# A change to a kernel

A Trainium2 kernel in raw Bass. Each change is traced through the code before it is run; then its result is given, and at the end why.

## The inputs

From the reference program:

~~~python
kernel_name = 'mk_gnn_resnorm_d1_gnn_r8_02b777'
_drawn_inputs = setup_inputs
def setup_inputs(seed: int=0):
    np.random.seed(seed)
    _w = jnp.asarray
    def _rec_inputs():
        import jax
        import jax.numpy as jnp
        _gk = jax.random.key(seed)
        x = -0.000202 + 1 * jax.random.normal(jax.random.fold_in(_gk, 1), (12500, 128), jnp.float32)
        src = jax.random.randint(jax.random.fold_in(_gk, 2), (400000,), 0, 12500, jnp.int32)
        dst = jnp.minimum((12500 * jax.random.uniform(jax.random.fold_in(_gk, 3), (400000,)) ** 2.0).astype(jnp.int32), 99999)
        _o = jnp.argsort(dst, stable=True)
        src = src[_o]
        dst = dst[_o]
        return (x, src, dst)
    x, src, dst = _rec_inputs()
    def _L0_gnn_setup():
        import jax, jax.numpy as jnp
        import numpy as np
        N_NODES = 6250
        N_EDGES = 100000
        D_MODEL = 128
        N_HEAD = 8
        key = jax.random.key(seed)
        k1, k2, k3, k4, k5 = jax.random.split(key, 5)
        scale = 1.0 / np.sqrt(D_MODEL)
        return {'embeds': jax.random.normal(k1, (N_NODES, D_MODEL), dtype=jnp.float32), 'edge_index': jax.random.randint(k2, (2, N_EDGES), 0, N_NODES, dtype=jnp.int64), 'qTrans': jax.random.normal(k3, (D_MODEL, D_MODEL), dtype=jnp.float32) * scale, 'kTrans': jax.random.normal(k4, (D_MODEL, D_MODEL), dtype=jnp.float32) * scale, 'vTrans': jax.random.normal(k5, (D_MODEL, D_MODEL), dtype=jnp.float32) * scale, 'ln_scale': jnp.ones((D_MODEL,), dtype=jnp.float32), 'ln_bias': jnp.zeros((D_MODEL,), dtype=jnp.float32)}
    _L0_gnn_all = _L0_gnn_setup()
    _L0_gnn_in = {k: v for k, v in _L0_gnn_all.items() if k in ('qTrans', 'kTrans', 'vTrans', 'ln_scale', 'ln_bias')}
    del _L0_gnn_all
    return {'x': x, 'src': src, 'dst': dst, 'L0_gnn_qTrans': _L0_gnn_in['qTrans'], 'L0_gnn_kTrans': _L0_gnn_in['kTrans'], 'L0_gnn_vTrans': _L0_gnn_in['vTrans'], 'L0_gnn_ln_scale': _L0_gnn_in['ln_scale'], 'L0_gnn_ln_bias': _L0_gnn_in['ln_bias']}
def setup_inputs(seed=0):
    import zlib
    import numpy as np
    out = dict(_drawn_inputs(seed))
    spreads = {'L0_gnn_ln_scale': (1.0, 0.2), 'L0_gnn_ln_bias': (0.0, 0.1)}
    factors = {}
    for name, (base, spread) in spreads.items():
        noise = np.random.default_rng([zlib.crc32(name.encode()), seed]).standard_normal(out[name].shape)
        drawn = base * np.exp(spread * noise) if base else spread * noise
        out[name] = jnp.asarray(drawn.astype(out[name].dtype))
    for name, factor in factors.items():
        out[name] = (out[name] * factor).astype(out[name].dtype)
    return out
~~~

## The kernel

This version passes the check below. Parts that the changes do not touch are left out, as marked.

~~~python
import concourse.bass as bass
from concourse import mybir
from contextlib import ExitStack
P = 128
NODES, EDGES, D, H = 12500, 400000, 128, 8
HD = D // H
NB = -(-NODES // P)
TAIL = NODES - (NB - 1) * P
ROW = 4096
LOG_ROW, LOG_P = 12, 7
FULL_ROWS = EDGES // ROW
REST = EDGES - FULL_ROWS * ROW
FILLED = FULL_ROWS // 32 * 32
SENT_ROW = FULL_ROWS + 1
BPR = 4
SENT_COLS = BPR * P
PADB = BPR * (P - SENT_ROW)
assert PADB >= NB and P * ROW >= EDGES
LOC_SHIFT, BLK_SHIFT = 14, 22
KEY_BASE = 1 << 29
SENT_BIT = 1 << LOC_SHIFT
NO_BLOCK = P - 1
G = 4
FULL = (EDGES + NB * (P - 1)) // P
TILES = -(-FULL // G) * G
QUADS = TILES // G
ITERS = -(-QUADS // 4)
WD = D + H
KV = 2 * D
ORDER = [0, 4, 1, 5, 2, 6, 3, 7]
CH = 512
XC = 7
NCH = NB // XC
assert NCH * XC == NB
def flat(t, part_elems, off, dims, rows=P):
    dims = [d for d in dims if d[1] > 1] or [[1, 1]]
    return bass.AP(t, off, [[part_elems, rows]] + dims)
def bcast(v):
    return bass.AP(v.tensor, v.offset, [[0, P], [1, D]])
def build(nc, x, src, dst, wq, wk, wv, ln_scale, ln_bias, out):
    f32, bf16, i32 = mybir.dt.float32, mybir.dt.bfloat16, mybir.dt.int32
    ALU, ACT, AX = mybir.AluOpType, mybir.ActivationFunctionType, mybir.AxisListType
    ET = mybir.EngineType
    ctx = ExitStack()
    with ctx:
        def sb(name, shape, dt):
            return ctx.enter_context(nc.sbuf_tensor(name, shape, dt))
        def sem(name):
            return ctx.enter_context(nc.semaphore(name))
        kv_dram = nc.dram_tensor("kv_rows", [NB * P, KV], f32, kind="Internal").ap()
        q_nodes = sb("q_nodes", [P, NB * D], f32)
        acc = sb("acc", [P, NB * WD], f32)
        keys = sb("keys", [P, 2 * ROW], f32)
# ... lines 54 to 59 left out
        onehotT = sb("onehotT", [P, 2, G * P], f32)
# ... lines 61 to 74 left out
        last_step = sb("last_step", [P, 1], f32)
        small_i = sb("small_i", [P, 2], i32)
        src_in = acc[:, 0:ROW].bitcast(i32)
        dst_in = acc[:, ROW:2 * ROW].bitcast(i32)
        E2 = EDGES // P
        src_cnt = acc[:, 2 * ROW:2 * ROW + E2].bitcast(i32)
        junk = acc[:, 2 * ROW + E2:2 * ROW + E2 + (E2 + 1) // 2].bitcast(bf16)
        assert 2 * ROW + E2 + (E2 + 1) // 2 <= NB * WD
        xs = kv[:, :, :, :].rearrange("p a b c -> p (a b c)")[:, 0:2 * XC * D].rearrange("p (s b d) -> p s b d", s=2, b=XC)
        kv_out_buf = wgt[:, :, :, :].rearrange("p a b c -> p (a b c)")[:, 0:2 * KV].rearrange("p (s c) -> p s c", s=2)
        cnt = onehot32[:, 1, 0:NB + 1]
        thr = onehot32[:, 1, P:P + NB + 1]
        mask = onehot[:, :, :].rearrange("p a b -> p (a b)").bitcast(f32)[:, 0:BPR * PADB].rearrange("p (i b) -> p i b", i=BPR)
        cnt_f = prod[:, 0:P]
        cnt_i = prod[:, P:2 * P].bitcast(i32)
        pad = onehot32[:, 1, 2 * P:2 * P + PADB]
        padsel = onehotT[:, :, :].rearrange("p a b -> p (a b)")[:, 0:BPR * PADB].rearrange("p (i b) -> p i b", i=BPR)
        cut = att[:, 0, 0:BPR]
        cut_raw = att[:, 0, BPR:2 * BPR]
        kv_flat = kv[:, :, :, :].rearrange("p a b c -> p (a b c)")
        blk_parts = [blk_pack[:, :]] + [v[0:1, 0:QUADS] for v in (
            onehot32[:, :, :].rearrange("p a b -> p (a b)").bitcast(i32),
            onehotT[:, :, :].rearrange("p a b -> p (a b)").bitcast(i32),
            wgt[:, :, :, :].rearrange("p a b c -> p (a b c)").bitcast(i32))]
        assert QUADS <= 2 * G * P
        s_rank = kv_flat[:, 2 * XC * D:2 * XC * D + 2 * SENT_COLS]
        s_val = kv_flat[:, 2 * XC * D + 2 * SENT_COLS:2 * XC * D + 4 * SENT_COLS]
        s_step = onehot32[:, :, :].rearrange("p a b -> p (a b)")
        assert 2 * XC * D + 4 * SENT_COLS <= 4 * G * KV and 2 * SENT_COLS <= 2 * G * P
        psum = ctx.enter_context(nc.psum_tensor("psum", [P, 8 * CH], f32))
        def bank(n):
            return psum[:, n * CH:(n + 1) * CH]
        consts = sem("consts")
        const_v = sem("const_v")
        fill = sem("fill")
        src_in_s, dst_in_s, cnt_in_s = sem("src_loaded"), sem("dst_loaded"), sem("cnt_loaded")
        w_in, tail_in = sem("w_loaded"), sem("x_tail_loaded")
        x_in = [sem("x_loaded_0"), sem("x_loaded_1")]
        settled_p, settled_v = sem("settled_pool"), sem("settled_dve")
        chain_v = sem("dve_step")
        chain_p = sem("pool_step")
        counted, totals = sem("counted"), sem("totals")
        cuts_ready, sents_ready, sents_in = sem("cuts_ready"), sem("sents_ready"), sem("sents_in")
# ... lines 118 to 121 left out
        decoded = sem("decoded")
# ... lines 123 to 127 left out
        xf_in = [sem(f"x_again_{n}") for n in range(4)]
        sc_in = sem("scale_loaded")
        stored = [sem(f"out_stored_{n}") for n in range(4)]
        chain_1, chain_2 = sem("first_norm_step"), sem("second_norm_step")
        var1, std1, coef1, norm1, res2, var2, std2, coef2, norm2 = (sem(n) for n in (
            "var1", "std1", "coef1", "norm1", "res2", "var2", "std2", "coef2", "norm2"))
        block = ctx.enter_context(nc.Block())
        def side(buf):
            return buf * ROW
        NTR = 2 * LOG_P + 1
        def plan():
            steps = [("rows", k, j) for k in range(1, LOG_ROW + 1) for j in range(k - 1, -1, -1)]
            n = 0
            for k in range(LOG_ROW + 1, LOG_ROW + LOG_P + 1):
                steps.append(("flip", n, k))
                steps += [("cols", k, j) for j in range(k - 1, LOG_ROW - 1, -1)]
                steps.append(("flip", n + 1, k))
                least = LOG_P if k == LOG_ROW + LOG_P else 0
                steps += [("rows", k, j) for j in range(LOG_ROW - 1, least - 1, -1)]
                n += 2
            steps.append(("flip", n, 0))
            return steps
        PLAN = plan()
        def buffers():
            at, found = 0, []
            for kind, _, _ in PLAN:
                found.append(at)
                at = 1 - at
            return found + [at]
        BUF = buffers()
        FLIPS = [(s, PLAN[s][1], PLAN[s][2]) for s in range(len(PLAN)) if PLAN[s][0] == "flip"]
        assert len(FLIPS) == NTR
        CUTS_AT = PLAN.index(("rows", LOG_ROW, 8))
        SENTS_AT = PLAN.index(("rows", LOG_ROW, 1))
        SENT_BUF = BUF[SENTS_AT + 1]
        END = BUF[-1]
        IDX = 1 - END
        tiles_i = keys[:, side(END):side(END) + TILES].bitcast(i32)
        idx_i = keys[:, side(IDX):side(IDX) + TILES].bitcast(i32)
        def quad_columns(q):
            both = keys[:, :].bitcast(i32).rearrange("p (two c) -> p two c", two=2)
            return both[:, :, bass.ds(q * G, G)]
        FIRST_IS_IDX = IDX == 0
        R_IDX, R_LOC = (0, 1) if FIRST_IS_IDX else (1, 0)
        def seg(j, t):
            return bank(4 + 2 * (j % 2) + t // 2)[:, (t % 2) * WD:(t % 2 + 1) * WD]
        CLAMPED = "each packed block is the minimum of itself and NB - 1, taken on the chip"
        def has(q):
            return not isinstance(q, int) or q < QUADS
        def packed_blocks(engine, first_quad, n):
            return nc.values_load_multi_w_load_instructions(blk_pack[0:1, bass.ds(first_quad, n)], engines=(engine,),
                                                            min_val=0, max_val=(1 << G * LOG_P) - 1,
                                                            skip_runtime_bounds_check_because=CLAMPED)[1]
        def places(packed, width):
            fields = [(packed >> (LOG_P * t)) & (P - 1) if t < G - 1 else packed >> (LOG_P * t) for t in range(G)]
            return [nc.snap(nc.s_assert_within(f, 0, NB - 1, skip_runtime_bounds_check_because=CLAMPED) * width)
                    for f in fields]
        FIN = NCH
        SLOT = ROW // 2
        def res(u):
            return keys[:, u * SLOT:u * SLOT + XC * D].rearrange("p (b d) -> p b d", b=XC)
        def res_b(u):
            return keys[:, u * SLOT + XC * D:u * SLOT + 2 * XC * D].rearrange("p (b d) -> p b d", b=XC)
        STAT = 21
        assert 2 * XC * D + XC * STAT <= SLOT
        def stat(u):
            return keys[:, u * SLOT + 2 * XC * D:u * SLOT + 2 * XC * D + XC * STAT].rearrange("p (b s) -> p b s", b=XC)
        xs4 = kv_flat[:, 0:4 * XC * D].rearrange("p (s b d) -> p s b d", s=4, b=XC)
        scale_bc = prod[:, 0:D]
        bias_bc = prod[:, D:2 * D]
        @block.sync
        def _(sp):
            even = FULL_ROWS // 16 * 16
            assert even <= FILLED
            for t, into, done in ((src, src_in, src_in_s), (dst, dst_in, dst_in_s)):
                sp.dma_start(into[0:even, :], t[0:even * ROW].rearrange("(p c) -> p c", c=ROW)).then_inc(done, 16)
            sp.wait_ge(fill, 2)
            for t, into, done in ((src, src_in, src_in_s), (dst, dst_in, dst_in_s)):
                sp.dma_start(into[even:FULL_ROWS, :], t[even * ROW:FULL_ROWS * ROW].rearrange("(p c) -> p c", c=ROW)).then_inc(done, 16)
                sp.dma_start(into[FULL_ROWS:FULL_ROWS + 1, 0:REST], t[FULL_ROWS * ROW:EDGES].rearrange("(p c) -> p c", p=1)).then_inc(done, 16)
            sp.dma_start(src_cnt, src.rearrange("(p c) -> p c", p=P)).then_inc(cnt_in_s, 16)
            for n, w in enumerate((wq, wk, wv)):
                sp.dma_start(w_all[:, n * D:(n + 1) * D], w).then_inc(w_in, 16)
            sp.wait_ge(consts, 1)
            sp.dma_start(x_tail[0:TAIL, :], x[(NB - 1) * P:NODES, :]).then_inc(tail_in, 16)
            def load_x(c, nblocks, into, slot, done):
                rows = x[bass.ds(c * XC * P, nblocks * P), :]
                sp.dma_start(into[:, slot, 0:nblocks, :], rows.rearrange("(b p) d -> p b d", p=P)).then_inc(done, 16)
            load_x(0, XC, xs, 0, x_in[0])
            load_x(1, XC, xs, 1, x_in[1])
            def prep(i, last, before_last):
                for u in range(2 * XC):
                    b = i * (2 * XC) + u
                    sp.wait_ge(qkv_sb, b + 1)
                    sp.dma_start(kv_dram[bass.ds(b * P, P), :], kv_out_buf[:, u % 2, :]).then_inc(kv_out[u % 2], 16)
                    if u % XC == XC - 1 and not last:
                        c = 2 * i + (2 if u < XC else 3)
                        sp.wait_ge(xt_psum, b + 1)
                        n = XC - 1 if before_last and u >= XC else XC
                        load_x(c, n, xs, u // XC, x_in[u // XC])
# ... lines 228 to 235 left out
            prep(NCH // 2 - 1, True, False)
            sp.wait_ge(w_done, QUADS)
            sp.dma_start(scale_bc, bcast(ln_scale)).then_inc(sc_in, 16)
            sp.dma_start(bias_bc, bcast(ln_bias)).then_inc(sc_in, 16)
            def load_again(c, u, full, old):
                if old:
                    sp.wait_ge(res2, c - 3)
                rows = XC if full else XC - 1
                load_x(c, rows, xs4, u, xf_in[u])
                if not full:
                    sp.dma_start(xs4[0:TAIL, u, XC - 1, :], x[(NB - 1) * P:NODES, :]).then_inc(xf_in[u], 16)
            def store(c, u, full):
                sp.wait_ge(norm2, c + 1)
                rows = XC if full else XC - 1
                to = out[bass.ds(c * XC * P, rows * P), :]
                sp.dma_start(to.rearrange("(b p) d -> p b d", p=P), res(u)[:, 0:rows, :]).then_inc(stored[u], 16)
                if not full:
                    sp.dma_start(out[(NB - 1) * P:NODES, :], res(u)[0:TAIL, XC - 1, :]).then_inc(stored[u], 16)
            for c in range(4):
                load_again(c, c, True, False)
# ... lines 256 to 263 left out
            for u in range(4):
                sp.wait_ge(stored[u], 16 * len(range(u, FIN, 4)) + (16 if (FIN - 1) % 4 == u else 0))
        @block.gpsimd
        def _(pool):
            steps = [0]
            def link(ins):
                steps[0] += 1
                ins.then_inc(chain_p, 1)
                pool.wait_ge(chain_p, steps[0])
            pool.memset(x_tail[:, :], 0.0).then_inc(consts, 1)
            pool.wait_ge(consts, 1)
# ... lines 275 to 298 left out
            def settle():
                pool.sem_inc(settled_p, 1)
# ... lines 301 to 320 left out
            link(pool.tensor_scalar(rank.bitcast(i32), val, float(1 << BLK_SHIFT), float(KEY_BASE + SENT_BIT), ALU.mult, ALU.add))
            pool.tensor_scalar(val, rank, sign[lo:P, 0:1], None, ALU.mult).then_inc(sents_ready, 1)
            pool.wait_ge(sents_ready, 1)
            pool.memset(acc[:, :], 0.0).then_inc(acc_zero, 1)
            pool.wait_ge(acc_zero, 1)
            base = steps[0]
            for s in range(2):
                pool.wait_ge(kv_out[s], 16 * (NB // 2))
            def gather(i, first):
                for j in range(4):
                    q = i * 4 + j
                    if not has(q):
                        break
                    pool.wait_ge(ring_ready, q + 1)
                    if not first:
                        pool.wait_ge(w_done, q - 3)
                    settle()
                    for t in range(G):
                        pool.indirect_dma_start(kv[:, j, t, :], None, kv_dram,
                                                bass.IndirectOffsetOnAxis(ap=ring[:, j, R_IDX, t:t + 1], axis=0)
                                                ).then_inc(gathered[j], 16)
            gather(0, True)
            with pool.Fori(1, ITERS - 1) as i:
                gather(i, False)
            gather(ITERS - 1, False)
            pool.wait_ge(sc_in, 32)
            def bc(v, n=XC):
                return v.unsqueeze(1).to_broadcast([P, n, D])
            def final(i, slots):
                for u in range(slots):
                    c = 4 * i + u
                    n = c * 2 + total_split
                    pool.wait_ge(norm1, c + 1)
                    pool.tensor_tensor(res_b(u), res_b(u), bc(scale_bc), ALU.mult).then_inc(chain_p, 1)
                    pool.wait_ge(chain_p, n + 1)
                    pool.tensor_tensor(res_b(u), res_b(u), bc(bias_bc), ALU.add).then_inc(chain_p, 1)
                    pool.wait_ge(chain_p, n + 2)
                    pool.tensor_tensor(res_b(u), res_b(u), xs4[:, u, :, :], ALU.add).then_inc(res2, 1)
            total_split = base
            with pool.Fori(0, FIN // 4) as i:
                final(i, 4)
            final(FIN // 4, FIN % 4)
        @block.scalar
        def _(act):
            act.wait_ge(chain_p, POOL_CONSTS)
            act.wait_ge(cnt_in_s, 16)
            def count(t):
                act.activation(junk[:, 0:E2], src_cnt, ACT.Sign, bias=thr[:, bass.ds(t, 1)], scale=1.0,
                               accum_out=cnt[:, bass.ds(t, 1)]).then_inc(counted, 1)
                act.wait_ge(counted, t)
            with act.Fori(0, (NB - 1) // 12) as i:
# ... lines 372 to 375 left out
            def pair(g, u, first):
                b0 = g * (2 * XC) + 2 * u
                for h in range(2):
                    act.wait_ge(xt_psum, b0 + h + 1)
                    if not first:
                        act.wait_ge(proj, b0 + h - 1)
                    act.activation(xT[:, h, :], bank(h)[:, 0:P], ACT.Copy).then_inc(xt_sb, 1)
                for h in range(2):
                    act.wait_ge(proj, b0 + h + 1)
                    act.activation(q_nodes[:, bass.ds(b0 * D + h * D, D)], bank(2 + h)[:, 0:D], ACT.Copy).then_inc(q_stored, 1)
                    if not first:
                        act.wait_ge(kv_out[h], (u + g * XC) * 16)
                    act.activation(kv_out_buf[:, h, :], bank(2 + h)[:, D:3 * D], ACT.Copy).then_inc(qkv_sb, 1)
            def project(g):
                if g == 0:
                    pair(0, 0, True)
                with act.Fori(1 if g == 0 else 0, XC) as u:
                    pair(g, u, False)
            for s, n, k in FLIPS:
# ... lines 395 to 398 left out
                for pos, c in enumerate(ORDER):
# ... lines 400 to 404 left out
                    else:
                        signed = into_rows and k < LOG_ROW + LOG_P
                        sc = sign[:, k - LOG_ROW:k - LOG_ROW + 1] if signed else 1.0
                        act.activation(keys[:, to + c * CH:to + (c + 1) * CH], bank(pos), ACT.Copy, scale=sc).then_inc(c_moved, 1)
                if n % 2 == 1:
                    project(n // 2)
            act.wait_ge(decoded, 1)
            def copy_ring(q, j, gathers):
                if gathers is not None:
                    act.wait_ge(gathered[j], gathers)
                    act.wait_ge(oh_ready, q - 3)
                act.activation(ring[:, j, :, :], quad_columns(q), ACT.Copy).then_inc(ring_ready, 1)
            def expand(q, j, first2):
                act.wait_ge(oh_ready, q + 1)
                if not first2:
                    act.wait_ge(seg_ready, q - 1)
                act.activation(onehot32[:, j % 2, :], onehot[:, j % 4, :], ACT.Copy).then_inc(oh32_ready, 1)
            def exps(q, j, first2):
                act.wait_ge(att_done, q + 1)
                if not first2:
                    act.wait_ge(seg_ready, q - 1)
                a = att[:, j % 2, :].rearrange("p (g h) -> p g h", g=G)
                act.activation(wgt[:, j % 2, :, D:WD], a, ACT.Exp).then_inc(exp_ready, 1)
            def move_T(q, j, first2):
                act.wait_ge(t_ready, q + 1)
                if not first2:
                    act.wait_ge(q_ready, q - 1)
                act.activation(onehotT[:, j % 2, :], bank(j % 2)[:, 0:CH // 2].bitcast(bf16), ACT.Copy).then_inc(ohT_ready, 1)
            for q in range(4):
                copy_ring(q, q, None)
            act.wait_ge(decoded, 2)
            for q in range(3):
                move_T(q, q, q < 2)
            exps(0, 0, True)
            def steps(i, first):
                for j in range(4):
                    s = i * 4 + j
                    if has(s + 4):
                        copy_ring(s + 4, j, i * (16 * G) + 16 * G)
                    if has(s):
                        expand(s, j, first and j < 2)
                    if has(s + 1):
                        exps(s + 1, j + 1, first and j == 0)
                    if has(s + 3):
                        move_T(s + 3, j + 3, False)
            steps(0, True)
            with act.Fori(1, ITERS - 2) as i:
                steps(i, False)
            steps(ITERS - 2, False)
            steps(ITERS - 1, False)
            def root(u, o, var, std, c):
                act.wait_ge(var, c + 1)
                act.activation(stat(u)[:, :, o + 2], stat(u)[:, :, o + 1], ACT.Sqrt).then_inc(std, 1)
            def normalise(u, o, coef, norm, c, a, b):
                act.wait_ge(coef, c + 1)
                for k in range(XC):
                    ins = act.activation(b[:, k, :], a[:, k, :], ACT.Identity, scale=stat(u)[:, k, o + 3:o + 4],
                                         bias=stat(u)[:, k, o + 4:o + 5])
                ins.then_inc(norm, 1)
            def final(i, slots, old, new):
                for u in range(slots):
                    c, v = 4 * i + u, (u + 2) % 4
                    if new:
                        root(u, 6, var1, std1, c)
                    if old or u >= 2:
                        root(v, 16, var2, std2, c - 2)
                    if new:
                        normalise(u, 6, coef1, norm1, c, res(u), res_b(u))
                    if old or u >= 2:
                        normalise(v, 16, coef2, norm2, c - 2, res_b(v), res(v))
            final(0, 4, False, True)
            with act.Fori(1, FIN // 4) as i:
                final(i, 4, True, True)
            final(FIN // 4, 2, True, True)
            for c in (FIN, FIN + 1):
                v = (c - 2) % 4
                root(v, 16, var2, std2, c - 2)
                normalise(v, 16, coef2, norm2, c - 2, res_b(v), res(v))
        @block.tensor
        def _(pe):
            pe.wait_ge(consts, 3)
            pe.wait_ge(counted, NB - 1)
            pe.matmul(bank(4)[:, 0:NB + 1], ones[:, :], cnt, start=True, stop=True).then_inc(totals, 1)
            pe.wait_ge(w_in, 48)
            pe.wait_ge(tail_in, 16)
            def pair(g, u, first, last):
# ... lines 491 to 497 left out
                for h in range(2):
                    pe.wait_ge(xt_sb, b0 + h + 1)
                    if not first:
                        pe.wait_ge(qkv_sb, b0 + h - 1)
                    pe.matmul(bank(2 + h)[:, 0:3 * D], xT[:, h, :], w_all[:, :], start=True, stop=True).then_inc(proj, 1)
            def project(g):
                pe.wait_ge(x_in[0], 16 * g + 16)
                pe.wait_ge(x_in[1], 16 * g + 16)
                for u in range(XC):
                    pair(g, u, g + u == 0, g == NCH // 2 - 1 and u == XC - 1)
                pe.wait_ge(qkv_sb, (g + 1) * 2 * XC)
            for s, n, k in FLIPS:
                at = side(BUF[s])
                for pos, c in enumerate(ORDER):
                    pe.wait_ge(c_sorted, 8 * n + pos + 1)
                    if n:
                        pe.wait_ge(c_moved, 8 * (n - 1) + pos + 1)
                    for g in range(CH // P):
                        o = c * CH + g * P
                        ins = pe.transpose(bank(pos)[:, g * P:(g + 1) * P], keys[:, at + o:at + o + P], ident[:, :])
                    ins.then_inc(c_flipped, 1)
                if n % 2 == 1:
                    pe.wait_ge(c_moved, 8 * (n + 1))
                    project(n // 2)
            pe.wait_ge(c_moved, 8 * NTR)
            pe.wait_ge(q_stored, NB)
            pe.wait_ge(decoded, 3)
            def transposes(q, j, first2):
                pe.wait_ge(oh_ready, q + 1)
                if not first2:
                    pe.wait_ge(ohT_ready, q - 1)
                for t in range(G):
                    ins = pe.transpose(bank(j % 2)[:, t * P // 2:(t + 1) * P // 2].bitcast(bf16),
                                       onehot[:, j % 4, t * P:(t + 1) * P], ident16[:, :])
                ins.then_inc(t_ready, 1)
            def gather_q(q, j, packed, first2):
                at = places(packed, D)
                pe.wait_ge(ohT_ready, q + 1)
                if not first2:
                    pe.wait_ge(att_done, q - 1)
                for t in range(G):
                    ins = pe.matmul(bank(2 + j % 2)[:, t * D:(t + 1) * D], onehotT[:, j % 2, t * P:(t + 1) * P],
                                    q_nodes[:, bass.ds(at[t], D)], start=True, stop=True)
                ins.then_inc(q_ready, 1)
            def segment_sum(q, j, first2):
                pe.wait_ge(w_done, q + 1)
                pe.wait_ge(oh32_ready, q + 1)
                if not first2:
                    pe.wait_ge(acc_done, (q - 1) * G)
                for t in range(G):
                    ins = pe.matmul(seg(j, t), onehot32[:, j % 2, t * P:(t + 1) * P], wgt[:, j % 2, t, :], start=True, stop=True)
                ins.then_inc(seg_ready, 1)
            early = packed_blocks(ET.PE, 0, 2)
            for q in range(3):
                transposes(q, q, q < 2)
                if q < 2:
                    gather_q(q, q, early[q], True)
            def steps(i, first):
                n = sum(has(i * 4 + 2 + j) for j in range(4))
                if n:
                    later = packed_blocks(ET.PE, i * 4 + 2, n)
                for j in range(4):
                    s = i * 4 + j
                    if has(s + 2):
                        gather_q(s + 2, j + 2, later[j], False)
                    if has(s + 3):
                        transposes(s + 3, j + 3, False)
                    if has(s - 1) and not (first and j == 0):
                        segment_sum(s - 1, j + 3, first and j <= 2)
            steps(0, True)
            with pe.Fori(1, ITERS - 2) as i:
                steps(i, False)
            steps(ITERS - 2, False)
            steps(ITERS - 1, False)
            if QUADS % 4 == 0:
                segment_sum(QUADS - 1, 3, False)
        @block.vector
        def _(dve):
            steps_v = [0]
            def link(ins):
                steps_v[0] += 1
                ins.then_inc(chain_v, 1)
                dve.wait_ge(chain_v, steps_v[0])
            dve.memset(src_in[FILLED:P, :], NO_BLOCK * P).then_inc(fill, 1)
            dve.memset(dst_in[FILLED:P, :], SENT_BIT).then_inc(fill, 1)
            dve.wait_ge(chain_p, 1)
            for m in range(LOG_P):
                link(dve.tensor_scalar(sign_i[:, m:m + 1], part_no[:, :], m, 1, ALU.logical_shift_right, ALU.bitwise_and))
            dve.tensor_scalar(sign[:, :], sign_i[:, :], -2.0, 1.0, ALU.mult, ALU.add).then_inc(const_v, 1)
            dve.wait_ge(const_v, 1)
            link(dve.tensor_scalar(key_const[:, :], part_no[:, :], 31, KEY_BASE, ALU.logical_shift_left, ALU.bitwise_or))
# ... lines 589 to 593 left out
            link(dve.tensor_tensor(first, other, dst_in, ALU.bitwise_or))
            def exchange(to, at, k, j, negated=False, c=None, rows=P):
                o = 0 if c is None else c * CH
                n = ROW if c is None else CH
# ... lines 598 to 627 left out
            def exchange_halves(to, at, c):
                a, b = (keys[:, at + h + c * CH:at + h + (c + 1) * CH] for h in (0, ROW // 2))
                dve.tensor_tensor(keys[:, to + c * CH:to + (c + 1) * CH], a, b, ALU.min)
                return dve.tensor_tensor(keys[:, to + ROW // 2 + c * CH:to + ROW // 2 + (c + 1) * CH], a, b, ALU.max)
# ... lines 632 to 684 left out
            def decode(lo, hi, n):
                for t in range(G):
                    dve.tensor_scalar(blk_parts[t][:, lo:hi], by_quad[:, t, lo:hi], BLK_SHIFT, P - 1, ALU.logical_shift_right, ALU.bitwise_and)
                cols = slice(lo * G, hi * G)
                link(dve.tensor_scalar(idx_i[:, cols], tiles_i[:, cols], (1 << LOC_SHIFT) - 1, None, ALU.bitwise_and))
                dve.tensor_scalar(tiles_i[:, cols], tiles_i[:, cols], LOC_SHIFT, 2 * P - 1, ALU.logical_shift_right,
                                  ALU.bitwise_and).then_inc(decoded, 1)
                dve.wait_ge(decoded, n)
            for n in range(2):
                dve.wait_ge(kv_out[n], 16 * (NB // 2))
            decode(0, 4, 1)
            decode(4, QUADS, 2)
            def onehots(q, j, first):
                dve.wait_ge(ring_ready, q + 1)
                if not first:
                    dve.wait_ge(t_ready, q - 3)
                    dve.wait_ge(oh32_ready, q - 3)
                oh = onehot[:, j % 4, :].rearrange("p (g n) -> p g n", g=G)
                dve.tensor_tensor(oh, iota16[:, :].unsqueeze(1).to_broadcast([P, G, P]),
                                  ring[:, j % 4, R_LOC, :].unsqueeze(2).to_broadcast([P, G, P]), ALU.is_equal
                                  ).then_inc(oh_ready, 1)
            def products(q, j, arrived):
                dve.wait_ge(gathered[j % 4], arrived)
                dve.wait_ge(q_ready, q + 1)
                p = prod[:, :].rearrange("p (g d) -> p g d", g=G)
                ps = bank(2 + j % 2).rearrange("p (g d) -> p g d", g=G)
                dve.tensor_tensor(p, kv[:, j % 4, :, 0:D], ps, ALU.mult).then_inc(chain_v, 1)
            def reduce_heads(q, j):
                dve.wait_ge(chain_v, base_v + 2 * q + 1)
                dve.tensor_reduce(att[:, j % 2, :], prod[:, :].rearrange("p (gh e) -> p gh e", e=HD), AX.X, ALU.add
                                  ).then_inc(chain_v, 1)
            def clip(q, j):
                dve.wait_ge(chain_v, base_v + 2 * q + 2)
                dve.tensor_scalar(att[:, j % 2, :], att[:, j % 2, :], -10.0, 10.0, ALU.max, ALU.min).then_inc(att_done, 1)
            def weight(q, j):
                dve.wait_ge(exp_ready, q + 1)
                w = wgt[:, j % 2, :, 0:D].rearrange("p g (h e) -> p g h e", h=H)
                v = kv[:, j % 4, :, D:KV].rearrange("p g (h e) -> p g h e", h=H)
                e = wgt[:, j % 2, :, D:WD].unsqueeze(3).to_broadcast([P, G, H, HD])
                dve.tensor_tensor(w, v, e, ALU.mult).then_inc(w_done, 1)
            def accumulate(q, j, t, at, first):
                if t == 0:
                    dve.wait_ge(seg_ready, q + 1)
                if not (first and t == 0):
                    dve.wait_ge(acc_done, q * G + t)
                a = acc[:, bass.ds(at[t], WD)]
                dve.tensor_tensor(a, a, seg(j, t), ALU.add).then_inc(acc_done, 1)
            for q in range(3):
                onehots(q, q, True)
            for t in range(G):
                part = blk_parts[t]
                link(dve.tensor_scalar(part, part, float(NB - 1), None, ALU.min))
                if t:
                    link(dve.tensor_scalar(part, part, LOG_P * t, None, ALU.logical_shift_left))
                    ins = dve.tensor_tensor(blk_parts[0], blk_parts[0], part, ALU.bitwise_or)
                    if t < G - 1:
                        link(ins)
            ins.then_inc(decoded, 1)
            dve.wait_ge(decoded, 3)
            base_v = steps_v[0]
            dve.wait_ge(acc_zero, 1)
            products(0, 0, 16 * G)
            reduce_heads(0, 0)
            clip(0, 0)
            def steps(i, first):
                for j in range(4):
                    s = i * 4 + j
                    old = has(s - 2) and not (first and j < 2)
                    new = has(s + 1)
                    if has(s - 1) and not (first and j == 0):
                        weight(s - 1, j + 3)
                    if has(s + 3):
                        onehots(s + 3, j + 3, first and j == 0)
                    if j == 0:
                        start = 0 if first else i * 4 - 2
                        packed = packed_blocks(ET.DVE, start, 2 if first else sum(has(start + n) for n in range(4)))
                    if old:
                        at = places(packed[j - 2 if first else j], WD)
                    if new:
                        products(s + 1, j + 1, (i + (j + 1) // 4) * (16 * G) + 16 * G)
                    def add(t):
                        if old:
                            accumulate(s - 2, j + 2, t, at, first and j == 2)
                    add(0)
                    if new:
                        reduce_heads(s + 1, j + 1)
                    add(1)
                    if new:
                        clip(s + 1, j + 1)
                    add(2)
                    add(3)
            steps(0, True)
            with dve.Fori(1, ITERS - 2) as i:
                steps(i, False)
            steps(ITERS - 2, False)
            steps(ITERS - 1, False)
            left = [q for q in (QUADS - 2, QUADS - 1) if q >= 4 * ITERS - 2]
            if QUADS % 4 == 0:
                weight(QUADS - 1, 3)
            if left:
                packed = packed_blocks(ET.DVE, left[0], len(left))
            for n, q in enumerate(left):
                at = places(packed[n], WD)
                for t in range(G):
                    accumulate(q, q % 4, t, at, False)
            dve.wait_ge(acc_done, QUADS * G)
            STEPS_1, STEPS_2 = 7, 3
            def stats(a, u, o, eps, chain, at, done):
                for b in range(XC):
                    ins = dve.bn_stats(stat(u)[:, b, o - 6:o], a[:, b, :])
                ins.then_inc(chain, 1)
                dve.wait_ge(chain, at + 1)
                dve.sem_inc(settled_v, 1)
                for b in range(XC):
                    ins = dve.bn_aggr(stat(u)[:, b, o:o + 2], stat(u)[:, b, o - 6:o])
                ins.then_inc(chain, 1)
                dve.wait_ge(chain, at + 2)
                dve.tensor_scalar(stat(u)[:, :, o + 1], stat(u)[:, :, o + 1], eps, None, ALU.add).then_inc(done, 1)
            def coefs(u, o, std, coef, chain, at, c):
                dve.wait_ge(std, c + 1)
                dve.reciprocal(stat(u)[:, :, o + 3], stat(u)[:, :, o + 2]).then_inc(chain, 1)
                dve.wait_ge(chain, at + 1)
                dve.scalar_tensor_tensor(stat(u)[:, :, o + 4], stat(u)[:, :, o], -1.0, stat(u)[:, :, o + 3],
                                         ALU.mult, ALU.mult).then_inc(coef, 1)
            def head(c, u, i, old, extra):
                at = c * STEPS_1
                sums = acc[:, bass.ds(c * (XC * WD), XC * WD)].rearrange("p (b w) -> p b w", b=XC)
                recip = stat(u)[:, :, 12:12 + H]
                r4 = res(u).rearrange("p b (h e) -> p b h e", h=H)
                s4 = sums[:, :, 0:D].rearrange("p b (h e) -> p b h e", h=H)
                if old:
                    dve.wait_ge(stored[u], 16 * i)
                dve.tensor_scalar(recip, sums[:, :, D:WD], 1e-8, None, ALU.add).then_inc(chain_1, 1)
                dve.wait_ge(chain_1, at + 1)
                dve.reciprocal(recip, recip).then_inc(chain_1, 1)
                dve.wait_ge(chain_1, at + 2)
                dve.tensor_tensor(r4, s4, recip.unsqueeze(3).to_broadcast([P, XC, H, HD]), ALU.mult).then_inc(chain_1, 1)
                dve.wait_ge(chain_1, at + 3)
                dve.wait_ge(xf_in[u], 16 * (i + 1) + extra)
                dve.tensor_tensor(res(u), res(u), xs4[:, u, :, :], ALU.add).then_inc(chain_1, 1)
                dve.wait_ge(chain_1, at + 4)
                stats(res(u), u, 6, 1e-6, chain_1, at + 4, var1)
            def second(c, u):
                dve.wait_ge(res2, c + 1)
                stats(res_b(u), u, 16, 1e-5, chain_2, c * STEPS_2, var2)
            def final(i, slots, old):
                for u in range(slots):
                    c, v = 4 * i + u, (u + 2) % 4
                    ragged = isinstance(i, int) and c == FIN - 1
                    head(c, u, i, old, 16 if ragged else 0)
                    if old or u >= 2:
                        second(c - 2, v)
                    coefs(u, 6, std1, coef1, chain_1, c * STEPS_1 + 6, c)
                    if old or u >= 2:
                        coefs(v, 16, std2, coef2, chain_2, (c - 2) * STEPS_2 + 2, c - 2)
            final(0, 4, False)
            with dve.Fori(1, FIN // 4) as i:
                final(i, 4, True)
            final(FIN // 4, 2, True)
            for c in (FIN, FIN + 1):
                v = (c - 2) % 4
                second(c - 2, v)
                coefs(v, 16, std2, coef2, chain_2, (c - 2) * STEPS_2 + 2, c - 2)
_INS = ["x", "src", "dst", "L0_gnn_qTrans", "L0_gnn_kTrans", "L0_gnn_vTrans", "L0_gnn_ln_scale", "L0_gnn_ln_bias"]
POOL_CONSTS = 10
def kernel(**inputs):
    import numpy as _np
    import concourse.bacc as _bacc
    from concourse import mybir as _mybir
    from concourse.bass_utils import run_bass_kernel_spmd as _run
    nc = _bacc.Bacc("TRN2", target_bir_lowering=False, num_devices=1)
    arrays, args = {}, []
    for name in _INS:
        a = _np.ascontiguousarray(inputs[name])
        arrays[f"in_{name}"] = a
        args.append(nc.dram_tensor(f"in_{name}", a.shape, _mybir.dt.from_np(a.dtype), kind="ExternalInput").ap())
    args.append(nc.dram_tensor("out_0", (NODES, D), _mybir.dt.float32, kind="ExternalOutput").ap())
    build(nc, *args)
    r = _run(nc, [arrays], core_ids=[0])
    return r.results[0]["out_0"]
~~~

## The check

Each version is built for the chip and then run in the instruction-level simulator with its race detector on. The run must end, and the outputs must be finite and agree with the reference within bounds. A version can fail by a data race, a semaphore race, a deadlock, NaN or inf, wrong values, a read of memory that it has not written, or a refusal by the build. The simulator fills memory that was never written with NaN and refuses most reads of bytes that still belong to an earlier tile.

## Change 1, to the kernel above

~~~diff
--- before.py
+++ after.py
@@ -93,10 +93,10 @@
         cut_raw = att[:, 0, BPR:2 * BPR]
         kv_flat = kv[:, :, :, :].rearrange("p a b c -> p (a b c)")
         blk_parts = [blk_pack[:, :]] + [v[0:1, 0:QUADS] for v in (
+            keys[:, ROW - QUADS:ROW].bitcast(i32),
             onehot32[:, :, :].rearrange("p a b -> p (a b)").bitcast(i32),
-            onehotT[:, :, :].rearrange("p a b -> p (a b)").bitcast(i32),
             wgt[:, :, :, :].rearrange("p a b c -> p (a b c)").bitcast(i32))]
-        assert QUADS <= 2 * G * P
+        assert QUADS <= 2 * G * P and TILES + QUADS <= ROW
         s_rank = kv_flat[:, 2 * XC * D:2 * XC * D + 2 * SENT_COLS]
         s_val = kv_flat[:, 2 * XC * D + 2 * SENT_COLS:2 * XC * D + 4 * SENT_COLS]
         s_step = onehot32[:, :, :].rearrange("p a b -> p (a b)")
@@ -182,6 +182,7 @@
             fields = [(packed >> (LOG_P * t)) & (P - 1) if t < G - 1 else packed >> (LOG_P * t) for t in range(G)]
             return [nc.snap(nc.s_assert_within(f, 0, NB - 1, skip_runtime_bounds_check_because=CLAMPED) * width)
                     for f in fields]
+        STEPS_1, STEPS_2 = 7, 3
         FIN = NCH
         SLOT = ROW // 2
         def res(u):
@@ -349,14 +350,13 @@
             def final(i, slots):
                 for u in range(slots):
                     c = 4 * i + u
-                    n = c * 2 + total_split
+                    n = c * 2 + base
+                    pool.wait_ge(chain_1, c * STEPS_1 + 4)
+                    pool.tensor_tensor(xs4[:, u, :, :], xs4[:, u, :, :], bc(bias_bc), ALU.add).then_inc(chain_p, 1)
                     pool.wait_ge(norm1, c + 1)
                     pool.tensor_tensor(res_b(u), res_b(u), bc(scale_bc), ALU.mult).then_inc(chain_p, 1)
-                    pool.wait_ge(chain_p, n + 1)
-                    pool.tensor_tensor(res_b(u), res_b(u), bc(bias_bc), ALU.add).then_inc(chain_p, 1)
                     pool.wait_ge(chain_p, n + 2)
                     pool.tensor_tensor(res_b(u), res_b(u), xs4[:, u, :, :], ALU.add).then_inc(res2, 1)
-            total_split = base
             with pool.Fori(0, FIN // 4) as i:
                 final(i, 4)
             final(FIN // 4, FIN % 4)
@@ -464,10 +464,10 @@
             def final(i, slots, old, new):
                 for u in range(slots):
                     c, v = 4 * i + u, (u + 2) % 4
+                    if old or u >= 2:
+                        root(v, 16, var2, std2, c - 2)
                     if new:
                         root(u, 6, var1, std1, c)
-                    if old or u >= 2:
-                        root(v, 16, var2, std2, c - 2)
                     if new:
                         normalise(u, 6, coef1, norm1, c, res(u), res_b(u))
                     if old or u >= 2:
@@ -521,7 +521,6 @@
                     project(n // 2)
             pe.wait_ge(c_moved, 8 * NTR)
             pe.wait_ge(q_stored, NB)
-            pe.wait_ge(decoded, 3)
             def transposes(q, j, first2):
                 pe.wait_ge(oh_ready, q + 1)
                 if not first2:
@@ -547,11 +546,12 @@
                 for t in range(G):
                     ins = pe.matmul(seg(j, t), onehot32[:, j % 2, t * P:(t + 1) * P], wgt[:, j % 2, t, :], start=True, stop=True)
                 ins.then_inc(seg_ready, 1)
-            early = packed_blocks(ET.PE, 0, 2)
             for q in range(3):
                 transposes(q, q, q < 2)
-                if q < 2:
-                    gather_q(q, q, early[q], True)
+            pe.wait_ge(decoded, 3)
+            early = packed_blocks(ET.PE, 0, 2)
+            for q in range(2):
+                gather_q(q, q, early[q], True)
             def steps(i, first):
                 n = sum(has(i * 4 + 2 + j) for j in range(4))
                 if n:
@@ -733,9 +733,8 @@
                 onehots(q, q, True)
             for t in range(G):
                 part = blk_parts[t]
-                link(dve.tensor_scalar(part, part, float(NB - 1), None, ALU.min))
+                link(dve.tensor_scalar(part, part, float(NB - 1), float(1 << LOG_P * t), ALU.min, ALU.mult))
                 if t:
-                    link(dve.tensor_scalar(part, part, LOG_P * t, None, ALU.logical_shift_left))
                     ins = dve.tensor_tensor(blk_parts[0], blk_parts[0], part, ALU.bitwise_or)
                     if t < G - 1:
                         link(ins)
@@ -788,63 +787,75 @@
                 for t in range(G):
                     accumulate(q, q % 4, t, at, False)
             dve.wait_ge(acc_done, QUADS * G)
-            STEPS_1, STEPS_2 = 7, 3
-            def stats(a, u, o, eps, chain, at, done):
+            def bn(u, a, o, chain):
                 for b in range(XC):
                     ins = dve.bn_stats(stat(u)[:, b, o - 6:o], a[:, b, :])
                 ins.then_inc(chain, 1)
-                dve.wait_ge(chain, at + 1)
+            def aggregate(u, o, chain, n):
+                dve.wait_ge(chain, n)
                 dve.sem_inc(settled_v, 1)
                 for b in range(XC):
                     ins = dve.bn_aggr(stat(u)[:, b, o:o + 2], stat(u)[:, b, o - 6:o])
                 ins.then_inc(chain, 1)
-                dve.wait_ge(chain, at + 2)
+            def add_eps(u, o, eps, chain, n, done):
+                dve.wait_ge(chain, n)
                 dve.tensor_scalar(stat(u)[:, :, o + 1], stat(u)[:, :, o + 1], eps, None, ALU.add).then_inc(done, 1)
-            def coefs(u, o, std, coef, chain, at, c):
+            def inverse(u, o, std, chain, c):
                 dve.wait_ge(std, c + 1)
                 dve.reciprocal(stat(u)[:, :, o + 3], stat(u)[:, :, o + 2]).then_inc(chain, 1)
-                dve.wait_ge(chain, at + 1)
+            def shift(u, o, coef, chain, n):
+                dve.wait_ge(chain, n)
                 dve.scalar_tensor_tensor(stat(u)[:, :, o + 4], stat(u)[:, :, o], -1.0, stat(u)[:, :, o + 3],
                                          ALU.mult, ALU.mult).then_inc(coef, 1)
-            def head(c, u, i, old, extra):
-                at = c * STEPS_1
-                sums = acc[:, bass.ds(c * (XC * WD), XC * WD)].rearrange("p (b w) -> p b w", b=XC)
-                recip = stat(u)[:, :, 12:12 + H]
-                r4 = res(u).rearrange("p b (h e) -> p b h e", h=H)
-                s4 = sums[:, :, 0:D].rearrange("p b (h e) -> p b h e", h=H)
+            def step(c, u, i, old, new, extra):
+                v = (u + 2) % 4
+                n1, n2 = c * STEPS_1, (c - 2) * STEPS_2
+                if new:
+                    sums = acc[:, bass.ds(c * (XC * WD), XC * WD)].rearrange("p (b w) -> p b w", b=XC)
+                    recip = stat(u)[:, :, 12:12 + H]
+                    dve.tensor_scalar(recip, sums[:, :, D:WD], 1e-8, None, ALU.add).then_inc(chain_1, 1)
                 if old:
-                    dve.wait_ge(stored[u], 16 * i)
-                dve.tensor_scalar(recip, sums[:, :, D:WD], 1e-8, None, ALU.add).then_inc(chain_1, 1)
-                dve.wait_ge(chain_1, at + 1)
-                dve.reciprocal(recip, recip).then_inc(chain_1, 1)
-                dve.wait_ge(chain_1, at + 2)
-                dve.tensor_tensor(r4, s4, recip.unsqueeze(3).to_broadcast([P, XC, H, HD]), ALU.mult).then_inc(chain_1, 1)
-                dve.wait_ge(chain_1, at + 3)
-                dve.wait_ge(xf_in[u], 16 * (i + 1) + extra)
-                dve.tensor_tensor(res(u), res(u), xs4[:, u, :, :], ALU.add).then_inc(chain_1, 1)
-                dve.wait_ge(chain_1, at + 4)
-                stats(res(u), u, 6, 1e-6, chain_1, at + 4, var1)
-            def second(c, u):
-                dve.wait_ge(res2, c + 1)
-                stats(res_b(u), u, 16, 1e-5, chain_2, c * STEPS_2, var2)
-            def final(i, slots, old):
-                for u in range(slots):
-                    c, v = 4 * i + u, (u + 2) % 4
-                    ragged = isinstance(i, int) and c == FIN - 1
-                    head(c, u, i, old, 16 if ragged else 0)
-                    if old or u >= 2:
-                        second(c - 2, v)
-                    coefs(u, 6, std1, coef1, chain_1, c * STEPS_1 + 6, c)
-                    if old or u >= 2:
-                        coefs(v, 16, std2, coef2, chain_2, (c - 2) * STEPS_2 + 2, c - 2)
-            final(0, 4, False)
+                    dve.wait_ge(res2, c - 1)
+                    bn(v, res_b(v), 16, chain_2)
+                if new:
+                    dve.wait_ge(chain_1, n1 + 1)
+                    dve.reciprocal(recip, recip).then_inc(chain_1, 1)
+                if old:
+                    aggregate(v, 16, chain_2, n2 + 1)
+                if new:
+                    if i is not None:
+                        dve.wait_ge(stored[u], 16 * i)
+                    dve.wait_ge(chain_1, n1 + 2)
+                    dve.tensor_tensor(res(u).rearrange("p b (h e) -> p b h e", h=H),
+                                      sums[:, :, 0:D].rearrange("p b (h e) -> p b h e", h=H),
+                                      recip.unsqueeze(3).to_broadcast([P, XC, H, HD]), ALU.mult).then_inc(chain_1, 1)
+                if old:
+                    add_eps(v, 16, 1e-5, chain_2, n2 + 2, var2)
+                if new:
+                    dve.wait_ge(chain_1, n1 + 3)
+                    dve.wait_ge(xf_in[u], 16 * ((0 if i is None else i) + 1) + extra)
+                    dve.tensor_tensor(res(u), res(u), xs4[:, u, :, :], ALU.add).then_inc(chain_1, 1)
+                    dve.wait_ge(chain_1, n1 + 4)
+                    bn(u, res(u), 6, chain_1)
+                if old:
+                    inverse(v, 16, std2, chain_2, c - 2)
+                if new:
+                    aggregate(u, 6, chain_1, n1 + 5)
+                if old:
+                    shift(v, 16, coef2, chain_2, n2 + 3)
+                if new:
+                    add_eps(u, 6, 1e-6, chain_1, n1 + 6, var1)
+                    inverse(u, 6, std1, chain_1, c)
+                    shift(u, 6, coef1, chain_1, n1 + 7)
+            for c in range(4):
+                step(c, c, None, c >= 2, True, 0)
             with dve.Fori(1, FIN // 4) as i:
-                final(i, 4, True)
-            final(FIN // 4, 2, True)
+                for u in range(4):
+                    step(4 * i + u, u, i, True, True, 0)
+            for c in range(FIN // 4 * 4, FIN):
+                step(c, c % 4, FIN // 4, True, True, 16 if c == FIN - 1 else 0)
             for c in (FIN, FIN + 1):
-                v = (c - 2) % 4
-                second(c - 2, v)
-                coefs(v, 16, std2, coef2, chain_2, (c - 2) * STEPS_2 + 2, c - 2)
+                step(c, c % 4, None, True, False, 0)
 _INS = ["x", "src", "dst", "L0_gnn_qTrans", "L0_gnn_kTrans", "L0_gnn_vTrans", "L0_gnn_ln_scale", "L0_gnn_ln_bias"]
 POOL_CONSTS = 10
 def kernel(**inputs):
~~~

### Trace

1. Hunks in order.
 - `blk_parts[1]` becomes row 0 of `keys[:, ROW - QUADS:ROW]`; `onehot32` becomes part 2, `wgt` stays part 3, `onehotT` is freed. The assert gains a term.
 - `STEPS_1, STEPS_2` move outward.
 - Pool `final`: bias is added into `xs4` after a new wait on `chain_1`; `res_b` is scaled, then `xs4` is added.
 - ACT `final`: the second-norm root comes before the first-norm root.
 - PE: `decoded, 3` moves behind the three early transposes.
 - DVE packing: min and shift become min and mult in one instruction.
 - DVE `final`: `head`/`second`/`coefs` become `step`, interleaving chunk c with chunk c-2.

2. Sizes. NB = 98; FULL = (400000 + 98*127)//128 = 3222; TILES = 3224; QUADS = 806; ITERS = 202. TILES + QUADS = 4030, below 4096, so the assert holds. The new part occupies columns 3290 to 4095 of buffer 0.

3. Which side is buffer 0? PLAN has 78 row steps, 28 column steps, 14 flips, 77 further row steps and a final flip: 198, so `END` is 0 and `IDX` is 1. The new part shares the side of `tiles_i`, which ends at column 3224. `quad_columns(q)` reaches `805 * 4 + 4` = 3224 too. The decoded tiles and the part are disjoint.

4. Does ACT's last flip still write these columns when `decode` writes the part? ACT moves eight chunks in `ORDER` 0,4,1,5,2,6,3,7. The tiles need those chunks, so `decode` must already be behind them. The part needs them too, up to chunk 7, at position 7. The DVE wait before `decode` is left out, as is the definition of `by_quad`. No printed line shows that wait stopping short of the full count, so this stays a residual doubt.

5. Part lifetimes. Part 2 in `onehot32` is overwritten first by `expand(0)`, which in ACT order follows `exps(0, 0, True)`, waiting on `att_done` 1. That comes from `clip(0, 0)`, after the packing and `dve.wait_ge(decoded, 3)`. Part 3 in `wgt` is first overwritten by the same `exps(0)`. Part 1 lies in `keys`, whose next writers there are `res_b(1)`/`stat(1)`, columns 2944 to 3986, after `dve.wait_ge(acc_done, QUADS * G)`. All closed.

6. Early PE work. `transposes(0)` and `(1)` need `oh_ready` 1 and 2; DVE runs `onehots` before packing. `move_T(0)` writes `onehotT`, no longer a part, so packing is not disturbed. `transposes(2)` waits `ohT_ready >= 1`, given by `move_T(0)`. `move_T(2)` waits `q_ready >= 1`; `gather_q(0)` gives it after `decoded` 3. DVE reaches 3 without needing `move_T(2)`, since the first three `onehots` skip their reuse waits. No cycle. `packed_blocks(ET.PE, 0, 2)` is still behind `pe.wait_ge(decoded, 3)`, so it reads finished packed words. The old `onehotT` user `padsel` precedes decode; ACT waits `decoded, 2` before `move_T`.

7. Min and mult. A value of at most 97 times 2^21 is 203,423,744: below 2^31, with a seven-bit significand. The Trainium skill's VectorE page says integers are computed in fp32 and are exact only below 2^24 in general, but this product is a small integer times a power of two, so fp32 holds it. The OR is a separate bitwise instruction. Both operations of the new instruction are arithmetic. Each `link` waits before the OR; `base_v` is read from the count afterwards, so fewer links do not shift later targets.

8. Pool bias. DVE's `chain_1` order per chunk is denominator add 1, reciprocal 2, product 3, residual add 4, bn 5, aggregate 6, inverse 7: seven, as `STEPS_1` says. For c = 0 Pool waits 4, for c = 5 it waits 39, for c = 13 it waits 95. At that count the residual add has read `xs4`, so altering it is safe. That add had itself waited for `xf_in`, so the load is ordered too. `chain_p` rises twice per chunk; `pool.wait_ge(chain_p, n + 2)` covers both writers before the sum. The reload waits `res2, c - 3`, meaning chunk c-4 has finished with the slot.

9. Ragged chunk 13, slot 1: rows 84 to 127 of block 6 are not reloaded, so they hold chunk 9's x plus bias. These are finite, ordered through `res2`, and those output rows are not stored. The value is scale*norm + (x + bias), equal up to rounding.

10. `step` counts. c = 0, 1: no old half. c = 2: `res2 >= 1`, n2 = 0; bn 1, aggregate waits 1 and gives 2, add_eps waits 2, inverse gives 3, shift waits 3. c = 5: n1 = 35, n2 = 9, `stored[1] >= 16`, `xf_in[1] >= 32`. c = 13: n1 = 91, n2 = 33, `stored[1] >= 48`, `xf_in[1] >= 64 + 16`. c = 14, 15: old only, slots 0 and 1, chunks 12 and 13. Each read of a just-written statistic has its chain wait in front.

11. Denominators now precede `stored[u]`. `recip` is stat columns 12 to 19, and column 19 is the scale (`o + 3`) of the second norm of chunk c-4 in that slot. Can ACT still be reading it? ACT runs `normalise(v, 16, ...)` for c-4 in trip c-2. In trip c-1 it then runs the root for c-1, and DVE's `inverse(u, 6, std1, ...)` in step c-1 waits for that root. The Trainium skill's TensorE page states ACT and DVE are strict FIFO, so this later root's completion stands behind the seven activations of c-4. For c = 4: chunk 0's normalise is in trip 2; step 3 waits `std1 >= 4` from trip 3. Ordered without `stored`. The product into `res(u)`, which the store DMA reads, remains behind `dve.wait_ge(stored[u], 16 * i)`.

12. Other stat overlaps. `bn(v, ..., 16, ...)` writes columns 10 to 15 of slot v, and column 10 is the first norm's bias. `res2, c - 1` implies `norm1` for c-2, whose activations read it. Columns 12 to 19 of slot v were read by the product of step c-2, already waited through `chain_1`.

13. Deadlock in the interleaving. DVE blocks in `inverse(v)` on `std2` for c-2 before giving `var1` for c. The swapped ACT order runs that root first, needing only `var2`, given earlier in the same step. ACT's preceding work, `normalise` 2 for c-3, needs `coef2` from step c-1. Then `var1`, `std1`, `coef1` follow. Pool's chunk c-2 needs `chain_1` and `norm1` from step c-2. The store of c-4 needs ACT trip c-2. Every need points backwards. The SP order in 256 to 263 is left out, but `coef2` now arrives earlier than before relative to `coef1`.

14. Weighing. The riskiest new access is `recip` over column 19 before the stored wait, closed by the `std1` wait of step c-1. The remaining doubt is chunk 7 of the last flip against the new part, whose wait is not printed. Nothing printed fails, so the forecast is a pass.

Verdict before the run: it passes the check (chance of passing: 83 in 100).

### Result

The version passed the check.

## Why change 1 passed

A near version failed with a data race:

~~~text
RaceCondition: Single-core race (core 0)
READ(onehotT) without proper synchronization with prior op WRITE(onehotT) which is Activation instruction #516, but this READ is only synchronized with Activation instructions through #514.
Prior Instruction I-1577 : ACT Activation wait:S[transposed]>=1 out=[dt.float32@onehotT_set:[[1024, 128], [1, 512]]] in=[dt.bfloat16@psum_set:[[8192, 128], [1, 512]], 0, 1, 0] func=ActivationFunctionType.Copy  update:S[onehotT_ready]++1
[cut]
~~~

From that version to this one:

~~~diff
--- before.py
+++ after.py
@@ -94,8 +94,8 @@
         kv_flat = kv[:, :, :, :].rearrange("p a b c -> p (a b c)")
         blk_parts = [blk_pack[:, :]] + [v[0:1, 0:QUADS] for v in (
+            keys[:, ROW - QUADS:ROW].bitcast(i32),
             onehot32[:, :, :].rearrange("p a b -> p (a b)").bitcast(i32),
-            onehotT[:, :, :].rearrange("p a b -> p (a b)").bitcast(i32),
             wgt[:, :, :, :].rearrange("p a b c -> p (a b c)").bitcast(i32))]
-        assert QUADS <= 2 * G * P
+        assert QUADS <= 2 * G * P and TILES + QUADS <= ROW
         s_rank = kv_flat[:, 2 * XC * D:2 * XC * D + 2 * SENT_COLS]
         s_val = kv_flat[:, 2 * XC * D + 2 * SENT_COLS:2 * XC * D + 4 * SENT_COLS]
~~~

The easiest place to break was the packing scratch. The change moves `pe.wait_ge(decoded, 3)` behind the three early `transposes`. So `move_T(0, 0, True)`, which needs only `t_ready` 1 behind ACT's `decoded` 2, can write `onehotT` while DVE is still in its packing loop, before that loop gives `decoded` its third count.

The line that keeps this right is `keys[:, ROW - QUADS:ROW].bitcast(i32)`. It puts one part in columns 3290 to 4095, beyond the tiles, which end at 3224, and no block part lies in `onehotT` any more. The other two parts are safe because `expand(0)` and `exps(0)` follow `att_done` 1, which comes after packing.

The near version differs only in this list and its assert, and kept `onehotT` as a part. Its message names an ACT write of 512 columns of `onehotT`, waiting `S[transposed]>=1` and raising `S[onehotT_ready]`: `move_T(0)`. The unsynchronised reader is cut; since that list is all that differs, and `gather_q` waits on `ohT_ready`, it is DVE's packing read of that part.

In the kernel before the change, `pe.wait_ge(decoded, 3)` stood before the transposes and protected the same part. The deciding rule, from the code and the message, is that no semaphore orders that read against this write.

On a chip. No chip run of this version is shown, and a pass in the simulator leaves that open.

The trace in hindsight. The forecast was right. Step 6 decided it: `move_T(0)` writes `onehotT`, "no longer a part, so packing is not disturbed", which is the near version's fault. Step 5 closed the two parts still lent, in `onehot32` and `wgt`. Step 4 rested on left-out lines, the DVE wait before `decode` and `by_quad`, for chunk 7 of the last flip; the pass shows no race reported there in the simulator. Step 13 left the unprinted SP lines 256 to 263 open; the run ended, so no deadlock came of it.

To carry over. When a wait is moved later so that early work overlaps a scratch phase, list every buffer that the released instructions write, also on engines further down the chain, and check that the phase no longer borrows any of them.
